# A change to a kernel

A Trainium2 kernel in Tile for eight cores. Each change is traced through the code before it is run; then its result is given, and at the end why.

## The inputs

From the reference program:

~~~python
kernel_name = 'mk_recurrent_d1_jaxref_r4_9e49bf'
~~~

The reference program's inputs, by name, type and shape, before any split over the cores:

~~~text
L0_attn_hidden_states: bfloat16 [4, 512, 512]
L0_attn_slope_rate: bfloat16 [16, 1, 1]
L0_attn_w_qkv: bfloat16 [6144, 512]
L0_attn_w_gate: bfloat16 [2048, 512]
L0_attn_w_out: bfloat16 [512, 2048]
L0_attn_norm_w: bfloat16 [2048]
L0_ffn_router_weight: bfloat16 [64, 512]
L0_ffn_router_bias: bfloat16 [64]
L0_ffn_expert_bias: bfloat16 [64, 512]
~~~

## The kernel

This version passes the check below.

~~~python
import concourse.bass as bass
import concourse.tile as tile
from concourse import mybir
from concourse.libnrt import (
    PhysicalAddress,
    get_dma_mask_from_physical,
    logical_to_physical_core_id,
)
from concourse.masks import make_identity
BF = mybir.dt.bfloat16
F32 = mybir.dt.float32
ACT = mybir.ActivationFunctionType
ALU = mybir.AluOpType
AX = mybir.AxisListType
POOL = mybir.EngineType.Pool
NH = 8
NT = 4
LN_EPS = 1e-5
RMS_EPS = 1e-6
def input_shard_spec():
    return {
        "L0_attn_hidden_states": (("core_a", "core_b"), None, None),
        "L0_attn_slope_rate": ("hbm", None, None),
        "L0_attn_w_qkv": ("hbm", None),
        "L0_attn_w_gate": ("hbm", None),
                "L0_attn_norm_w": ("hbm",),
            }
def _target(arm, rank):
    lg = arm.logical
    phys = logical_to_physical_core_id(
        lg - lg % 8 + rank, arm.node_id_4, trn_type="TRN2"
    )
    pa = PhysicalAddress.from_phys(phys)
    return pa, get_dma_mask_from_physical(arm.pa.phys, phys)
def kernel(tc, ins, outs):
    nc = tc.nc
    x = ins["L0_attn_hidden_states"]
    slope = ins["L0_attn_slope_rate"]
    wqkv = ins["L0_attn_w_qkv"]
    wgate = ins["L0_attn_w_gate"]
    wout = ins["L0_attn_w_out"]
    normw = ins["L0_attn_norm_w"]
    rw = ins["L0_ffn_router_weight"]
    rb = ins["L0_ffn_router_bias"]
    eb = ins["L0_ffn_expert_bias"]
    out = outs[0]
    with (
        tc.sbuf_pool(name="const", bufs=1) as cp,
        tc.sbuf_pool(name="work", bufs=2) as wp,
        tc.psum_pool(name="ps", bufs=1) as pp,
        tc.manual_schedule(),
    ):
        _body(tc, cp, wp, pp, x, slope, wqkv, wgate, wout, normw, rw, rb, eb, out)
def _body(tc, cp, wp, pp, x, slope, wqkv, wgate, wout, normw, rw, rb, eb, out):
    nc = tc.nc
    xt = cp.tile([128, NT, 512], BF, name="xt")
    slf = cp.tile([128, 8], F32, name="slf")
    nc.gpsimd.dma_start(
        out=slf[:], in_=slope.rearrange("h a b -> (a b) h").to_broadcast([128, 8])
    )
    for t in range(NT):
        eng = (nc.sync, nc.scalar)[t % 2]
        eng.dma_start(out=xt[:, t, :], in_=x[0, t * 128 : (t + 1) * 128, :])
    wq = cp.tile([128, NH, 4, 384], BF, name="wq")
    wg = cp.tile([128, 4, 1024], BF, name="wg")
    wo = cp.tile([128, 2 * NH, 512], BF, name="wo")
    rwt = cp.tile([128, 4, 64], BF, name="rwt")
    rwl = cp.tile([96, 512], BF, name="rwl")
    rbt = cp.tile([128, 64], BF, name="rbt")
    ebt = cp.tile([128, 512], BF, name="ebt")
    def load_head(h):
        nc.sync.dma_start(
            out=wq[:, h, :, :], in_=wqkv[h * 384 : (h + 1) * 384, :], transpose=True
        )
    def load_g(a, b):
        nc.sync.dma_start(
            out=wg[:, :, a * 128 : b * 128],
            in_=wgate[a * 128 : b * 128, :],
            transpose=True,
        )
    for h in range(2):
        nc.sync.dma_start(
            out=wq[:, h, :, 256:384],
            in_=wqkv[h * 384 + 256 : h * 384 + 384, :],
            transpose=True,
        )
    def load_qk(h):
        nc.sync.dma_start(
            out=wq[:, h, :, 0:256],
            in_=wqkv[h * 384 : h * 384 + 256, :],
            transpose=True,
        )
    load_qk(0)
    load_g(0, 2)
    load_qk(1)
    load_head(2)
    load_g(2, 4)
    load_head(3)
    load_head(4)
    wo_src = []
    def load_wo(a):
        if a == 0:
            hb = nc.sync.partition_id() & 1
            wo_src.append(nc.sync.snap(hb * 1024))
            wo_src.append(nc.sync.snap(1024 - hb * 1024))
        nc.sync.dma_start(
            out=wo[:, a * 8 : a * 8 + 8, :],
            in_=wout[:, bass.ds(wo_src[a], 1024)],
            transpose=True,
        )
    def load_after(h):
        if h == 1:
            load_g(4, 8)
            load_head(5)
        if h == 2:
            load_head(6)
            load_head(7)
        if h in (3, 4):
            load_wo(h - 3)
    warm = cp.tile([128, 512], BF, name="warm")
    nc.vector.memset(warm[:], 0.0)
    ident = cp.tile([128, 128], BF, name="ident")
    make_identity(nc, ident[:])
    ones_col = cp.tile([128, 1], BF, name="ones_col")
    nc.vector.memset(ones_col[:], 1.0)
    wb = cp.tile([128, 2, 64], BF, name="wb")
    mhalf = cp.tile([128, 4], F32, name="mhalf")
    nc.vector.memset(mhalf[:], -0.5)
    dist = cp.tile([128, 256], F32, name="dist")
    nc.gpsimd.iota(
        dist[:, 0:128],
        pattern=[[-1, 128]],
        base=0,
        channel_multiplier=1,
        allow_small_or_imprecise_dtypes=True,
    )
    nc.gpsimd.iota(
        dist[:, 128:256],
        pattern=[[-1, 128]],
        base=-1,
        channel_multiplier=0,
        allow_small_or_imprecise_dtypes=True,
    )
    kdd = cp.tile([128, 1], F32, name="kdd")
    nc.vector.tensor_copy(kdd[:], dist[:, 127:128])
    nc.vector.tensor_scalar_min(dist[:, 0:128], dist[:, 0:128], 0.0)
    primed = cp.tile([128, 1], F32, name="primed")
    nc.scalar.activation(primed[:], mhalf[:, 0:1], ACT.Exp)
    nc.gpsimd.dma_start(out=rwl[0:64, :], in_=rw[:, :])
    nc.gpsimd.dma_start(
        out=rwl[64:72, 0:128], in_=normw.rearrange("(h e) -> h e", e=128)
    )
    ps_warm = pp.tile([128, 512], F32, name="ps_warm", tag="sc", bufs=3)
    for i in range(9):
        if i == 5:
            pid_pe = nc.tensor.snap(nc.tensor.partition_id() & 1)
            own_pe = nc.tensor.snap(pid_pe * 256)
        nc.tensor.matmul(
            ps_warm[:], lhsT=warm[:, 0:128], rhs=warm[:], start=True, stop=True
        )
    st = cp.tile([128, NT, 6], F32, name="st")
    mv = cp.tile([128, NT, 2], F32, name="mv")
    rstd = cp.tile([128, NT], F32, name="rstd")
    ve = cp.tile([128, NT], F32, name="ve")
    xn = cp.tile([128, NT, 512], BF, name="xn")
    xnt = cp.tile([128, 4, 512], BF, name="xnt")
    mk = cp.tile([128, NH, 256], BF, name="mk")
    l128 = cp.tile([128, 8], F32, name="l128")
    kdec = cp.tile([128, 8], F32, name="kdec")
    nwh = cp.tile([128, 8], F32, name="nwh")
    def stats(t):
        nc.vector.bn_stats(out=st[:, t, :], in_=xt[:, t, :])
    def aggr(t):
        nc.vector.bn_aggr(out=mv[:, t, :], in_=st[:, t, :])
    def root(t):
        if t == 1:
            nc.gpsimd.tensor_scalar(
                ve[:, 1:2], vs1[:], 1.0 / 512, LN_EPS, op0=ALU.mult, op1=ALU.add
            )
        else:
            nc.vector.tensor_scalar(
                ve[:, t : t + 1], mv[:, t, 1:2], LN_EPS, None, op0=ALU.add
            )
        nc.gpsimd.tensor_tensor(
            out=rstd[:, t : t + 1],
            in0=ve[:, t : t + 1],
            in1=mhalf[:, 0:1],
            op=ALU.pow,
        )
    nm1 = cp.tile([128, 1], F32, name="nm1")
    vs1 = cp.tile([128, 1], F32, name="vs1")
    junk = cp.tile([128, 512], BF, name="junk")
    def stats_act():
        nc.scalar.activation(
            junk[:], xt[:, 1, :], ACT.Copy, scale=-1.0 / 512, accum_out=nm1[:]
        )
        nc.scalar.activation(
            junk[:], xt[:, 1, :], ACT.Square, bias=nm1[:], accum_out=vs1[:]
        )
    def apply(t):
        nc.vector.tensor_scalar(
            xn[:, t, :],
            xt[:, t, :],
            nm1[:] if t == 1 else mv[:, t, 0:1],
            rstd[:, t : t + 1],
            op0=ALU.add if t == 1 else ALU.subtract,
            op1=ALU.mult,
        )
    def trans(t):
        ps_x = pp.tile([128, 4, 128], BF, name="ps_x", tag="proj", bufs=3)
        for k in range(4):
            nc.tensor.transpose(
                ps_x[:, k, :], xn[:, t, k * 128 : (k + 1) * 128], ident[:]
            )
        return ps_x
    def evac(t, ps_x):
        if t >= 2:
            nc.vector.tensor_copy(xnt[:, :, t * 128 : (t + 1) * 128], ps_x[:])
        else:
            nc.scalar.copy(xnt[:, :, t * 128 : (t + 1) * 128], ps_x[:])
    def mk_exp(h):
        nc.scalar.activation(
            mk[:, h, 0:256], dist[:], ACT.Exp, scale=slf[:, h : h + 1]
        )
    def mk_fix(h):
        nc.gpsimd.affine_select(
            out=mk[:, h, 0:128],
            in_=mk[:, h, 0:128],
            pattern=[[1, 128]],
            compare_op=ALU.is_ge,
            fill=0.0,
            base=0,
            channel_multiplier=-1,
        )
    vv = cp.tile([128, NT, NH, 128], BF, name="vv")
    qT = cp.tile([128, NH, 512], BF, name="qT")
    kT = cp.tile([128, NH, 512], BF, name="kT")
    gw = cp.tile([128, NH, 512], BF, name="gw")
    hT = cp.tile([128, 2, 6, 256], BF, name="hT")
    hL = cp.tile([128, 2, 2, 256], BF, name="hL")
    sq = cp.tile([128, NH, 512], BF, name="sq")
    def v_part(ps, p, u, i):
        t = 2 * u + i
        for k in range(4):
            nc.tensor.matmul(
                ps[:, i, :, :],
                lhsT=xnt[:, k, t * 128 : (t + 1) * 128],
                rhs=wq[:, 2 * p : 2 * p + 2, k, 256:384],
                start=(k == 0),
                stop=(k == 3),
            )
    def v_tile(tag="proj"):
        return pp.tile([128, 2, 2, 128], F32, name="ps_v", tag=tag, bufs=3)
    def v_head(h):
        ps = pp.tile([128, NT, 128], F32, name="ps_v", tag="proj", bufs=3)
        for t in range(NT):
            for k in range(4):
                nc.tensor.matmul(
                    ps[:, t, :],
                    lhsT=xnt[:, k, t * 128 : (t + 1) * 128],
                    rhs=wq[:, h, k, 256:384],
                    start=(k == 0),
                    stop=(k == 3),
                )
        nc.scalar.activation(vv[:, :, h, :], ps[:], ACT.Silu)
    def v_act(p, u, ps):
        nc.scalar.activation(
            vv[:, 2 * u : 2 * u + 2, 2 * p : 2 * p + 2, :], ps[:], ACT.Silu
        )
    def proj(w):
        ps = pp.tile([128, 512], F32, name="ps_p", tag="proj", bufs=3)
        for k in range(4):
            nc.tensor.matmul(
                ps[:], lhsT=w(k), rhs=xnt[:, k, :], start=(k == 0), stop=(k == 3)
            )
        return ps
    def proj_k(h):
        ps = proj(lambda k: wq[:, h, k, 128:256])
        nc.scalar.activation(kT[:, h, :], ps[:], ACT.Silu)
    def proj_q(h):
        ps = proj(lambda k: wq[:, h, k, 0:128])
        nc.scalar.activation(qT[:, h, :], ps[:], ACT.Silu)
    def qk(h):
        proj_k(h)
        proj_q(h)
    def gate_mm(h):
        ps = proj(lambda k: wg[:, k, h * 128 : (h + 1) * 128])
        tg = wp.tile([128, 512], F32, name="tg")
        nc.scalar.activation(tg[:], ps[:], ACT.Tanh, scale=0.5)
        return tg
    def gate_w(h, tg):
        nc.vector.tensor_scalar(
            gw[:, h, :], tg[:], 1.0, nwh[:, h : h + 1], op0=ALU.add, op1=ALU.mult
        )
    def gate(h):
        gate_w(h, gate_mm(h))
    stats_act()
    mk_exp(0)
    stats(0)
    aggr(0)
    root(0)
    root(1)
    stats(2)
    xs = [None] * NT
    apply(0)
    xs[0] = trans(0)
    evac(0, xs[0])
    mk_exp(1)
    aggr(2)
    root(2)
    stats(3)
    aggr(3)
    root(3)
    ps_r = pp.tile([128, 4, 72], BF, name="ps_r", tag="misc", bufs=2)
    for k in range(4):
        n = 72 if k == 0 else 64
        nc.tensor.transpose(
            ps_r[:, k, 0:n],
            rwl[0:n, k * 128 : (k + 1) * 128],
            ident[0:n, 0:n],
        )
    v0 = v_tile("sc")
    v_part(v0, 0, 0, 0)
    for t in (1, 2, 3):
        apply(t)
        xs[t] = trans(t)
        if t == 1:
            evac(1, xs[1])
    evac(2, xs[2])
    evac(3, xs[3])
    v_part(v0, 0, 0, 1)
    v1 = v_tile("sc")
    v_part(v1, 0, 1, 0)
    v_part(v1, 0, 1, 1)
    nc.scalar.activation(l128[:], slf[:], ACT.Exp, scale=-128.0)
    nc.scalar.activation(kdec[:], slf[:], ACT.Exp, scale=kdd[:])
    mk_exp(2)
    nc.vector.tensor_copy(rwt[:], ps_r[:, :, 0:64])
    nc.vector.tensor_scalar(nwh[:], ps_r[:, 0, 64:72], 0.5, None, op0=ALU.mult)
    pid_v = nc.vector.snap(nc.vector.partition_id() & 1)
    own_v = nc.vector.snap(pid_v * 2)
    for h in range(3, NH):
        mk_exp(h)
    nc.gpsimd.dma_start(
        out=rbt[:], in_=rb.rearrange("(a e) -> a e", a=1).to_broadcast([128, 64])
    )
    for h in range(NH):
        mk_fix(h)
    for t in range(2):
        nc.gpsimd.dma_start(out=ebt[t * 64 : t * 64 + 64, :], in_=eb[:, :])
    qk(0)
    ps_l = pp.tile([128, 2, 64], F32, name="ps_l", tag="misc", bufs=2)
    for t in range(2):
        for k in range(4):
            nc.tensor.matmul(
                ps_l[:, t, :],
                lhsT=xnt[:, k, bass.ds(own_pe + t * 128, 128)],
                rhs=rwt[:, k, :],
                start=(k == 0),
                stop=(k == 3),
            )
    mx = cp.tile([128, 2], F32, name="mx")
    lg = cp.tile([128, 2, 64], F32, name="lg")
    for t in range(2):
        nc.vector.tensor_add(lg[:, t, :], ps_l[:, t, :], rbt[:])
    nc.vector.reduce_max(mx[:], lg[:], axis=AX.X)
    nc.vector.tensor_scalar(mx[:], mx[:], -0.5, None, op0=ALU.mult)
    th = cp.tile([128, 2, 64], F32, name="th")
    den = cp.tile([128, 2, 64], F32, name="den")
    ex = cp.tile([128, 2, 64], F32, name="ex")
    se = cp.tile([128, 2], F32, name="se")
    rs = cp.tile([128, 2], F32, name="rs")
    sw = cp.tile([128, 2], F32, name="sw")
    m8 = cp.tile([128, 2, 8], F32, name="m8")
    rest = cp.tile([128, 2, 64], F32, name="rest")
    wbt = cp.tile([128, 128], BF, name="wbt")
    gg = cp.tile([128, 2, 512], BF, name="gg")
    def router_tanh():
        for t in range(2):
            nc.scalar.activation(
                th[:, t, :],
                lg[:, t, :],
                ACT.Tanh,
                bias=mx[:, t : t + 1],
                scale=0.5,
            )
        nc.gpsimd.tensor_scalar(
            den[:], th[:], -1.0, 1.0, op0=ALU.mult, op1=ALU.add
        )
        nc.gpsimd.tensor_scalar(th[:], th[:], 1.0, None, op0=ALU.add)
    def router_exp():
        nc.vector.reciprocal(den[:], den[:])
    def router_sum():
        nc.vector.tensor_mul(ex[:], th[:], den[:])
        nc.vector.reduce_sum(se[:], ex[:], axis=AX.X)
    def router_topk():
        for t in range(2):
            nc.vector.max(out=m8[:, t, :], in_=ex[:, t, :])
            nc.vector.match_replace(
                out=rest[:, t, :],
                in_to_replace=m8[:, t, :],
                in_values=ex[:, t, :],
                imm_value=0.0,
            )
    def router_weights():
        nc.vector.reciprocal(rs[:], se[:])
        nc.vector.reduce_sum(sw[:], m8[:], axis=AX.X)
        nc.vector.tensor_mul(sw[:], sw[:], rs[:])
        nc.vector.tensor_sub(rest[:], ex[:], rest[:])
        for t in range(2):
            nc.vector.tensor_scalar(
                wb[:, t, :], rest[:, t, :], rs[:, t : t + 1], None, op0=ALU.mult
            )
    def router_tr():
        ps_w = pp.tile([128, 128], BF, name="ps_w", tag="misc", bufs=2)
        nc.tensor.transpose(ps_w[:], wb[:].rearrange("p a e -> p (a e)"), ident[:])
        nc.vector.tensor_copy(wbt[:], ps_w[:])
    def router_mm():
        ps_f = [
            pp.tile([128, 512], F32, name="ps_f", tag="misc", bufs=2) for _ in range(2)
        ]
        for t in range(2):
            nc.tensor.matmul(
                ps_f[t][:],
                lhsT=wbt[t * 64 : t * 64 + 64, :],
                rhs=ebt[t * 64 : t * 64 + 64, :],
                start=True,
                stop=True,
            )
        return ps_f
    def router_out(t, ps_f):
        fp = wp.tile([128, 512], F32, name="fp")
        nc.vector.scalar_tensor_tensor(
            fp[:],
            xn[:, bass.ds(own_v + t, 1), :].rearrange("p a f -> p (a f)"),
            sw[:, t : t + 1],
            ps_f[t][:],
            op0=ALU.mult,
            op1=ALU.add,
        )
        return fp
    def router_silu(t, fp):
        nc.scalar.activation(gg[:, t, :], fp[:], ACT.Silu)
    def ktr(h):
        ps = pp.tile([128, 3, 128], BF, name="ps_k", tag="sc", bufs=3)
        for j in range(3):
            nc.tensor.transpose(
                ps[:, j, :], kT[:, h, j * 128 : (j + 1) * 128], ident[:]
            )
        kd = wp.tile([128, 3, 128], BF, name="kd")
        nc.scalar.activation(kd[:], ps[:], ACT.Copy, scale=kdec[:, h : h + 1])
        return kd
    def ktd(h):
        kr = wp.tile([128, 3, 128], BF, name="kr")
        nc.sync.dma_start(out=kr[:], in_=kT[:, h, 0:384], transpose=True)
        load_after(h)
        return kr
    def kd_scale(h, kr):
        kd = wp.tile([128, 3, 128], BF, name="kds")
        nc.vector.tensor_scalar(kd[:], kr[:], kdec[:, h : h + 1], None, op0=ALU.mult)
        return kd
    def scores(h):
        qd = wp.tile([128, 3, 128], BF, name="qd")
        nc.vector.tensor_tensor(
            out=qd[:],
            in0=qT[:, h, 128:512].rearrange("p (a f) -> p a f", a=3),
            in1=mk[:, h : h + 1, 128:256].to_broadcast([128, 3, 128]),
            op=ALU.mult,
        )
        ps = pp.tile([128, 4, 128], F32, name="ps_a", tag="sc", bufs=3)
        for j in range(4):
            nc.tensor.matmul(
                ps[:, j, :],
                lhsT=kT[:, h, j * 128 : (j + 1) * 128],
                rhs=qT[:, h, j * 128 : (j + 1) * 128],
                start=True,
                stop=True,
            )
        pt = wp.tile([128, 4, 128], BF, name="pt")
        nc.vector.tensor_tensor(
            out=pt[:],
            in0=ps[:],
            in1=mk[:, h : h + 1, 0:128].to_broadcast([128, 4, 128]),
            op=ALU.mult,
        )
        return pt, qd
    def states(h, kd):
        ps = pp.tile([128, 3, 128], F32, name="ps_kv", tag="sc", bufs=3)
        for j in range(3):
            nc.tensor.matmul(
                ps[:, j, :], lhsT=kd[:, j, :], rhs=vv[:, j, h, :], start=True, stop=True
            )
        kv = wp.tile([128, 3, 128], BF, name="kv")
        nc.vector.tensor_copy(kv[:, 0, :], ps[:, 0, :])
        for j in (1, 2):
            nc.vector.scalar_tensor_tensor(
                kv[:, j, :],
                kv[:, j - 1, :],
                l128[:, h : h + 1],
                ps[:, j, :],
                op0=ALU.mult,
                op1=ALU.add,
            )
        return kv
    def mix(dst, h, blocks):
        pt, qd = pts[h]
        for j in blocks:
            nc.tensor.matmul(
                dst(j),
                lhsT=vv[:, j, h, :],
                rhs=pt[:, j, :],
                start=(j == blocks[0]),
                stop=(j == 0),
                skip_group_check=True,
            )
        for j in blocks:
            if j > 0:
                nc.tensor.matmul(
                    dst(j),
                    lhsT=kvs[h][:, j - 1, :],
                    rhs=qd[:, j - 1, :],
                    start=False,
                    stop=True,
                    skip_group_check=True,
                )
    def av_mm(h):
        ps = pp.tile([128, 512], F32, name="ps_o", tag="proj", bufs=3)
        mix(lambda j: ps[:, j * 128 : (j + 1) * 128], h, range(4))
        return ps
    def gated(h, ps):
        nc.vector.tensor_tensor(
            out=hT[:, :, h, :],
            in0=ps[:].rearrange("p (a f) -> p a f", a=2),
            in1=gw[:, h, :].rearrange("p (a f) -> p a f", a=2),
            op=ALU.mult,
        )
    def squared(h, ps):
        nc.scalar.activation(sq[:, h, :], ps[:], ACT.Square)
    def av(h):
        ps = av_mm(h)
        gated(h, ps)
        squared(h, ps)
    sqa = cp.tile([128, 512], F32, name="sqa")
    sqb = cp.tile([128, 512], BF, name="sqb")
    def add_sq(h):
        nc.gpsimd.tensor_tensor(
            out=sqb[:] if h == 6 else sqa[:],
            in0=sq[:, 0, :] if h == 1 else sqa[:],
            in1=sq[:, h, :],
            op=ALU.add,
        )
    def sums(ps_ss, src, first):
        for t in range(NT):
            nc.tensor.matmul(
                ps_ss[:, t : t + 1],
                lhsT=src[:, t * 128 : (t + 1) * 128],
                rhs=ones_col[:],
                start=(first and t == 0),
                stop=not first,
                skip_group_check=True,
            )
    hx = cp.tile([128, NH, 256], BF, name="hx")
    ssr = cp.tile([128, NT], F32, name="ssr")
    ssb = cp.tile([128, NT], F32, name="ssb")
    PIECES = (
        (0, 0, 256),
        (0, 256, 512),
        (1, 0, 128),
        (1, 128, 256),
        (1, 256, 384),
        (1, 384, 512),
    )
    STORES = ((0, 0, 256), (0, 256, 512), (1, 0, 256), (1, 256, 512))
    stores = [cp.tile([128, 8, 256], BF, name=f"gath{i}") for i in range(4)]
    gath = stores[:2] + [
        s_[:, :, a * 128 : a * 128 + 128] for s_ in stores[2:] for a in range(2)
    ]
    is0 = nc.sync.partition_id() == 0
    RG = [list(range(8))]
    pts = {}
    kvs = {}
    fps = {}
    krs = {}
    kds = {}
    for h in range(6):
        if h > 0:
            proj_k(h)
            krs[h] = ktd(h)
            kvs[h - 1] = states(h - 1, kds[h - 1])
            proj_q(h)
            av(h - 1)
        if h == 0:
            v_act(0, 0, v0)
            v_act(0, 1, v1)
        if h == 5:
            router_tr()
        tg = gate_mm(h)
        if h == 0:
            kds[0] = ktr(0)
        pts[h] = scores(h)
        gate_w(h, tg)
        if h > 0:
            kds[h] = kd_scale(h, krs[h])
        if h > 0:
            (None, router_exp, router_sum, router_topk, router_weights, list)[h]()
        if h == 0:
            router_tanh()
        if h == 5:
            ps_f = router_mm()
            fps[0] = router_out(0, ps_f)
        if h > 0:
            v_head(h + 1)
        if h > 1:
            add_sq(h - 1)
    proj_k(6)
    kvs[5] = states(5, kds[5])
    proj_q(6)
    kd = ktr(6)
    av(5)
    probe = cp.tile([1, 8], BF, name="probe")
    nc.gpsimd.tensor_copy(probe[:], hT[0:1, 0, 5, 0:8])
    with tc.collective(
        replica_groups=RG,
        shared_outs=[hx[:], ssr[:]] + [g_[:] for g_ in stores],
        sems=9,
    ) as cc:
        def send(*parts):
            for arm in tc.SwitchCoreId([POOL], n=256):
                rank = arm.logical % 8
                pa, mask = _target(arm, rank ^ 1)
                for dst, src, sem in parts:
                    cc.remote_dma(
                        dst,
                        src(rank),
                        remote_sem=cc.sems[sem],
                        pid=pa.pnc,
                        routing_id=pa.rid,
                        dma_engine_mask=mask,
                    )
        def heads(lo, hi, sem):
            if lo >= 6:
                src = lambda rank: hL[:, 1 - rank % 2, lo - 6 : hi - 6, :]
                return hx[:, lo:hi, :], src, sem
            return hx[:, lo:hi, :], lambda rank: hT[:, 1 - rank % 2, lo:hi, :], sem
        def send_heads(lo, hi, sem):
            send(heads(lo, hi, sem))
        ys = {}
        def oproj(i, heads, src, first=False, last=False):
            t, f0, f1 = PIECES[i]
            ps = ys[i][:, 0 : f1 - f0]
            for n, h in enumerate(heads):
                if src == "own":
                    g_, hh = (hT, h) if h < 6 else (hL, h - 6)
                    lhsT = g_[
                        :, bass.ds(pid_pe, 1), hh, t * 128 : (t + 1) * 128
                    ].rearrange("p a f -> p (a f)")
                    w = wo[:, h, f0:f1]
                else:
                    lhsT = hx[:, h, t * 128 : (t + 1) * 128]
                    w = wo[:, 8 + h, f0:f1]
                nc.tensor.matmul(
                    ps,
                    lhsT=lhsT,
                    rhs=w,
                    start=(first and n == 0),
                    stop=(last and n == len(heads) - 1),
                    skip_group_check=True,
                )
        send(heads(0, 2, 0), heads(2, 4, 0), heads(4, 6, 0))
        tg = gate_mm(7)
        router_silu(0, fps[0])
        fps[1] = router_out(1, ps_f)
        pts[6] = scores(6)
        add_sq(5)
        v_head(7)
        router_silu(1, fps[1])
        kvs[6] = states(6, kd)
        gate_w(7, tg)
        qk(7)
        kd = ktr(7)
        ys[0] = pp.tile([128, 512], F32, name="ps_y0", tag="sc", bufs=3)
        o6 = av_mm(6)
        squared(6, o6)
        o6n = cp.tile([128, 512], F32, name="o6n")
        nc.scalar.activation(o6n[:], o6[:], ACT.Copy, scale=nwh[:, 6:7])
        add_sq(6)
        cc.wait_inc(cc.sems[0], 48, acquire=[hx[:, 0:6, :]])
        oproj(0, range(2), "prt", first=True)
        pts[7] = scores(7)
        kvs[7] = states(7, kd)
        tg6 = gate_mm(6)
        oproj(0, range(2, 6), "prt")
        nc.vector.scalar_tensor_tensor(
            hL[:, :, 0, :],
            tg6[:].rearrange("p (a f) -> p a f", a=2),
            1.0,
            o6n[:].rearrange("p (a f) -> p a f", a=2),
            op0=ALU.add,
            op1=ALU.mult,
        )
        o7 = [
            pp.tile([128, 256], F32, name="ps_o7", tag="misc", bufs=2) for _ in range(2)
        ]
        for a in range(2):
            mix(
                lambda j: o7[a][:, (j - 2 * a) * 128 : (j - 2 * a + 1) * 128],
                7,
                range(2 * a, 2 * a + 2),
            )
            nc.scalar.activation(
                sq[:, 7, a * 256 : a * 256 + 256], o7[a][:], ACT.Square
            )
        for a in range(2):
            nc.vector.tensor_tensor(
                out=hL[:, a, 1, :],
                in0=o7[a][:],
                in1=gw[:, 7, a * 256 : a * 256 + 256],
                op=ALU.mult,
            )
        oproj(0, range(4), "own")
        ps_ss = pp.tile([128, 8], F32, name="ps_ss", tag="sc", bufs=3)
        sums(ps_ss, sqb, True)
        sums(ps_ss, sq[:, 7, :], False)
        nc.vector.tensor_scalar(
            ssb[:],
            ps_ss[:, 0:NT],
            1.0 / 2048,
            0.5 * RMS_EPS,
            op0=ALU.mult,
            op1=ALU.add,
        )
        send((ssr[:], lambda rank: ssb[:], 2), heads(6, 8, 1))
        ys[1] = pp.tile([128, 512], F32, name="ps_y1", tag="sc", bufs=3)
        oproj(0, (4, 5), "own")
        oproj(1, range(6), "prt", first=True)
        oproj(0, (6, 7), "own")
        oproj(1, range(2), "own")
        cc.wait_inc(cc.sems[1], 16, acquire=[hx[:, 6:8, :]])
        cc.wait_inc(cc.sems[2], 16, acquire=[ssr[:]])
        tot = cp.tile([128, 2], F32, name="tot")
        rr = [cp.tile([128, 1], F32, name=f"rr{t}") for t in range(2)]
        own2 = bass.ds(own_v, 2)
        nc.vector.tensor_add(tot[:], ssb[:, own2], ssr[:, own2])
        for t in range(2):
            nc.gpsimd.tensor_tensor(
                out=rr[t][:],
                in0=tot[:, t : t + 1],
                in1=mhalf[:, 0:1],
                op=ALU.pow,
            )
        oproj(0, (6, 7), "prt", last=True)
        oproj(1, range(2, 8), "own")
        oproj(1, (6, 7), "prt", last=True)
        for i in range(2, 6):
            ys[i] = pp.tile(
                [128, 512],
                F32,
                name=f"ps_y{i}",
                tag="proj" if i < 5 else "misc",
                bufs=3 if i < 5 else 2,
            )
        for i in range(2, 6):
            oproj(i, range(8), "own", first=True)
            oproj(i, range(8), "prt", last=True)
        for i, (t, f0, f1) in enumerate(PIECES):
            t1 = wp.tile([128, f1 - f0], BF, name=f"t1{f1 - f0}")
            nc.vector.scalar_tensor_tensor(
                t1[:],
                ys[i][:, 0 : f1 - f0],
                rr[t][:],
                gg[:, t, f0:f1],
                op0=ALU.mult,
                op1=ALU.mult,
            )
            nc.vector.tensor_tensor(
                out=gath[i][:, 0, :],
                in0=t1[:],
                in1=xt[:, bass.ds(own_v + t, 1), f0:f1].rearrange("p a f -> p (a f)"),
                op=ALU.add,
            )
        for arm in tc.SwitchCoreId([POOL], n=256):
            rank = arm.logical % 8
            pa, mask = _target(arm, 0)
            for i in range(len(PIECES)):
                if rank == 0:
                    cc.wait_inc(cc.sems[3 + i], 80, acquire=[gath[i][:, 1:8, :]])
                else:
                    cc.remote_dma(
                        gath[i][:, rank, :],
                        gath[i][:, 0, :],
                        remote_sem=cc.sems[3 + i],
                        pid=pa.pnc,
                        routing_id=pa.rid,
                        dma_engine_mask=mask,
                    )
        ov = out.rearrange("b (h t p) f -> t p (b h) f", h=2, t=2)
        for i, (t, f0, f1) in enumerate(STORES):
            nc.sync.dma_start(out=ov[t, :, :, f0:f1], in_=stores[i][:], cond=is0)
~~~

## The check

Each version is built for the chip and then run in the instruction-level simulator with its race detector on. The run must end, and the outputs must be finite and agree with the reference within bounds. A version can fail by a data race, a semaphore race, a deadlock, NaN or inf, wrong values, a read of memory that it has not written, or a refusal by the build. The simulator fills memory that was never written with NaN and refuses most reads of bytes that still belong to an earlier tile. Tile gives a tile its slot at its first write; tiles of one tag take their slots in the order in which the code first writes them, while other ready work may be reordered; a deadlock over slots is found when the kernel is built. The race detector takes semaphore waits and drains, with what follows from them, as order. Queue order serves between TensorE's matmuls and transposes, except in the row-tile case below; on another engine it does not order a compute instruction's write after an earlier compute instruction's read, whatever the distance. It also counts as data races, when nothing orders them, two engines on one PSUM bank and 32-partition quadrant, reads included; two matmuls from different row tiles of one tiling mode into one bank and quadrant; and two Pool instructions in which different Q7 cores both read or both write the same 16 partitions, the cores being counted from each operand's start partition. A wait on an engine's compute instruction covers its earlier compute instructions. Most reads of SBUF or PSUM bytes last written under another tensor's name are refused, padding included.

## Change 1, to the kernel above

~~~diff
--- before.py
+++ after.py
@@ -126,6 +126,8 @@
     wb = cp.tile([128, 2, 64], BF, name="wb")
     mhalf = cp.tile([128, 4], F32, name="mhalf")
     nc.vector.memset(mhalf[:], -0.5)
+    epst = cp.tile([128, 1], F32, name="epst")
+    nc.vector.memset(epst[:], LN_EPS)
     dist = cp.tile([128, 256], F32, name="dist")
     nc.gpsimd.iota(
         dist[:, 0:128],
@@ -145,7 +147,7 @@
     nc.vector.tensor_copy(kdd[:], dist[:, 127:128])
     nc.vector.tensor_scalar_min(dist[:, 0:128], dist[:, 0:128], 0.0)
     primed = cp.tile([128, 1], F32, name="primed")
-    nc.scalar.activation(primed[:], mhalf[:, 0:1], ACT.Exp)
+    nc.scalar.activation(primed[:], epst[:], ACT.Ln)
     nc.gpsimd.dma_start(out=rwl[0:64, :], in_=rw[:, :])
     nc.gpsimd.dma_start(
         out=rwl[64:72, 0:128], in_=normw.rearrange("(h e) -> h e", e=128)
@@ -172,21 +174,21 @@
         nc.vector.bn_stats(out=st[:, t, :], in_=xt[:, t, :])
     def aggr(t):
         nc.vector.bn_aggr(out=mv[:, t, :], in_=st[:, t, :])
-    def root(t):
-        if t == 1:
-            nc.gpsimd.tensor_scalar(
-                ve[:, 1:2], vs1[:], 1.0 / 512, LN_EPS, op0=ALU.mult, op1=ALU.add
-            )
-        else:
-            nc.vector.tensor_scalar(
-                ve[:, t : t + 1], mv[:, t, 1:2], LN_EPS, None, op0=ALU.add
-            )
+    def root_pool(t):
+        nc.vector.tensor_scalar(
+            ve[:, t : t + 1], mv[:, t, 1:2], LN_EPS, None, op0=ALU.add
+        )
         nc.gpsimd.tensor_tensor(
             out=rstd[:, t : t + 1],
             in0=ve[:, t : t + 1],
             in1=mhalf[:, 0:1],
             op=ALU.pow,
         )
+    def root_act(lo, hi, var, scale):
+        nc.scalar.activation(
+            ve[:, lo:hi], var, ACT.Ln, bias=epst[:], scale=scale
+        )
+        nc.scalar.activation(rstd[:, lo:hi], ve[:, lo:hi], ACT.Exp, scale=-0.5)
     nm1 = cp.tile([128, 1], F32, name="nm1")
     vs1 = cp.tile([128, 1], F32, name="vs1")
     junk = cp.tile([128, 512], BF, name="junk")
@@ -214,19 +216,23 @@
             )
         return ps_x
     def evac(t, ps_x):
-        if t >= 2:
+        if t % 2:
             nc.vector.tensor_copy(xnt[:, :, t * 128 : (t + 1) * 128], ps_x[:])
         else:
             nc.scalar.copy(xnt[:, :, t * 128 : (t + 1) * 128], ps_x[:])
-    def mk_exp(h):
-        nc.scalar.activation(
-            mk[:, h, 0:256], dist[:], ACT.Exp, scale=slf[:, h : h + 1]
-        )
-    def mk_fix(h):
+    dsl = cp.tile([128, NH, 256], F32, name="dsl")
+    def mk_scale(lo, hi):
+        for h in range(lo, hi):
+            nc.gpsimd.tensor_scalar(
+                dsl[:, h, :], dist[:], slf[:, h : h + 1], None, op0=ALU.mult
+            )
+    def mk_exp(lo, hi):
+        nc.scalar.activation(mk[:, lo:hi, :], dsl[:, lo:hi, :], ACT.Exp)
+    def mk_fix(lo, hi):
         nc.gpsimd.affine_select(
-            out=mk[:, h, 0:128],
-            in_=mk[:, h, 0:128],
-            pattern=[[1, 128]],
+            out=mk[:, lo:hi, 0:128],
+            in_=mk[:, lo:hi, 0:128],
+            pattern=[[0, hi - lo], [1, 128]],
             compare_op=ALU.is_ge,
             fill=0.0,
             base=0,
@@ -295,22 +301,16 @@
     def gate(h):
         gate_w(h, gate_mm(h))
     stats_act()
-    mk_exp(0)
     stats(0)
     aggr(0)
-    root(0)
-    root(1)
+    root_pool(0)
+    mk_scale(0, 4)
+    root_act(1, 2, vs1[:], 1.0 / 512)
     stats(2)
-    xs = [None] * NT
-    apply(0)
-    xs[0] = trans(0)
-    evac(0, xs[0])
-    mk_exp(1)
+    stats(3)
     aggr(2)
-    root(2)
-    stats(3)
     aggr(3)
-    root(3)
+    root_act(2, 4, mv[:, 2:4, 1:2].rearrange("p a b -> p (a b)"), 1.0)
     ps_r = pp.tile([128, 4, 72], BF, name="ps_r", tag="misc", bufs=2)
     for k in range(4):
         n = 72 if k == 0 else 64
@@ -319,33 +319,36 @@
             rwl[0:n, k * 128 : (k + 1) * 128],
             ident[0:n, 0:n],
         )
+    xs = []
+    for t in range(NT):
+        apply(t)
+        xs.append(trans(t))
+        if t == 0:
+            evac(0, xs[0])
+        if t == 2:
+            evac(2, xs[2])
+    evac(1, xs[1])
+    evac(3, xs[3])
     v0 = v_tile("sc")
     v_part(v0, 0, 0, 0)
-    for t in (1, 2, 3):
-        apply(t)
-        xs[t] = trans(t)
-        if t == 1:
-            evac(1, xs[1])
-    evac(2, xs[2])
-    evac(3, xs[3])
     v_part(v0, 0, 0, 1)
     v1 = v_tile("sc")
     v_part(v1, 0, 1, 0)
     v_part(v1, 0, 1, 1)
+    mk_exp(0, 4)
     nc.scalar.activation(l128[:], slf[:], ACT.Exp, scale=-128.0)
     nc.scalar.activation(kdec[:], slf[:], ACT.Exp, scale=kdd[:])
-    mk_exp(2)
     nc.vector.tensor_copy(rwt[:], ps_r[:, :, 0:64])
     nc.vector.tensor_scalar(nwh[:], ps_r[:, 0, 64:72], 0.5, None, op0=ALU.mult)
     pid_v = nc.vector.snap(nc.vector.partition_id() & 1)
     own_v = nc.vector.snap(pid_v * 2)
-    for h in range(3, NH):
-        mk_exp(h)
+    mk_exp(4, 8)
     nc.gpsimd.dma_start(
         out=rbt[:], in_=rb.rearrange("(a e) -> a e", a=1).to_broadcast([128, 64])
     )
-    for h in range(NH):
-        mk_fix(h)
+    mk_scale(4, 8)
+    mk_fix(0, 4)
+    mk_fix(4, 8)
     for t in range(2):
         nc.gpsimd.dma_start(out=ebt[t * 64 : t * 64 + 64, :], in_=eb[:, :])
     qk(0)
~~~

### Trace

1. Hunks in order.
 - Hunk 1 adds `epst` [128,1] F32 and its memset.
 - Hunk 2 makes `primed` an `ACT.Ln` of `epst`.
 - Hunk 3 replaces `root` by `root_pool` (VectorE add, Pool pow) and `root_act` (ScalarE Ln, then Exp with scale -0.5), writing columns of `ve` and `rstd`.
 - Hunk 4 sends odd t of `evac` to VectorE and even t to ScalarE. It adds `dsl` [128,8,256] F32, `mk_scale` (Pool, writes `dsl`), a ranged `mk_exp` (ScalarE, reads `dsl`, writes `mk`) and a ranged `mk_fix`.
 - Hunk 5 reorders the layernorm head and calls `mk_scale(0, 4)`.
 - Hunk 6 reorders apply/trans/evac (tag "proj", 3 bufs), and places `mk_exp(0, 4)`, `mk_exp(4, 8)`, `mk_scale(4, 8)`, `mk_fix(0, 4)`, `mk_fix(4, 8)`. No semaphore of the collective changes.

2. `epst`: does anything read it before its memset? `nc.vector.memset(epst[:], LN_EPS)` precedes `nc.scalar.activation(primed[:], epst[:], ACT.Ln)` in the code, and ln(1e-5) is about -11.5, finite. The two engines get a semaphore from Tile, since the write is traced first. Closed by the memset.

3. `root_pool(0)`: `ve[:, 0:1]` is written on VectorE from `mv[:, 0, 1:2]` after `aggr(0)`, and Pool raises it to -0.5 with `mhalf`. Both operands are written. `root_act(1, 2, vs1[:], 1.0 / 512)`: `vs1` comes from `stats_act()`, called first; the sum of centred squares times 1/512 plus `epst` is the variance plus eps. Ln, then Exp of -0.5 times it, gives the reciprocal root. Column 1 of `ve` and `rstd` is written before `apply(1)` reads it. The old Pool scaling for t=1 disappears together with its consumer, so no wait is orphaned.

4. `root_act(2, 4, mv[:, 2:4, 1:2].rearrange("p a b -> p (a b)"), 1.0)`: rows 2 and 3 of `mv` are written by `aggr(2)` and `aggr(3)`, two lines above. The view has steps of 2 elements and b has count 1, so the merge is one dim of [2, 2]; an ordinary strided read. Whether the builder accepts a merge over a count-1 dim with such a step is not visible in the printed lines. The output `ve[:, 2:4]` is [128,2], the same count.

5. Ln and Exp alternate on ScalarE. The Trainium skill's ScalarE: Activation LUTs page names a set holding exp and ln, and says loads are placed by the compiler before any function that needs one; at worst this costs time. The loose ulp budget for exp is far below a bf16 step after normalisation.

6. Slots of "proj" over t = 0..3. `trans(0)`, `trans(1)`, `trans(2)` take the three slots; `trans(3)` needs the slot of `xs[0]`. Is that slot freed by code written earlier? `evac(0, xs[0])` runs in the loop at t=0 on ScalarE, whose earlier instructions (`stats_act`, both `root_act`) depend only on loads and on VectorE instructions written earlier. So no cycle. At t=2, `evac(2, xs[2])` is on ScalarE, and `evac(1)`, `evac(3)` on VectorE follow `apply(3)`. The next "proj" users are the projections of `qk(0)`, after all four evacuations. No deadlock appears.

7. "sc" tag: `ps_warm`, `v0`, `v1` take three slots, as their order stays. `v_part(v0, 0, 0, 0)` reads `xnt` for t=0, and t=1 is read by the next part; `evac(0)` and `evac(1)` are both written in the code before. Closed by `evac(1, xs[1])` standing above `v0 = v_tile("sc")`.

8. `mk_scale(0, 4)` trips: h=0 writes `dsl[:, 0, :]` from `dist` and `slf[:, 0:1]`; h=1, 2, and last h=3 writes `dsl[:, 3, :]`. `dist` has been written by two iotas and clamped. The Pool operands all start at partition 0, so each Q7 core touches only its own 16 partitions. `slf` is loaded by DMA at the top. `mk_exp(0, 4)` comes later and reads `dsl[:, 0:4, :]`: written. The values are slope times nonpositive distances in fp32, as the old scale operand formed.

9. `mk_exp(4, 8)`: who has written `dsl[:, 4:8, :]` when it is traced? The order in hunk 6 is `mk_exp(4, 8)`, then the `rbt` DMA, then `mk_scale(4, 8)`. The call is `nc.scalar.activation(mk[:, lo:hi, :], dsl[:, lo:hi, :], ACT.Exp)` with lo=4, hi=8. The only writers of `dsl` are the loop `for h in range(lo, hi)` in `mk_scale`; before this point it has run only with (0, 4), h = 0, 1, 2, 3. Elements 1024..2047 of each partition's `dsl` row have no writer.

10. Could the later `mk_scale(4, 8)` still be ordered ahead of the read? Dependencies come from the access history in code order, so the read traced first becomes a read that the later write must wait for. The Pool write at h=4 therefore waits for ScalarE's Exp; the order is forced the wrong way, on every schedule. This also rules out a race as the form of the fault, since the pair is ordered.

11. Could those bytes hold something useful? `dsl` is a "const" tile with its own tag and one buffer, first written by `mk_scale(0, 4)`; no earlier tile shares its slot. Bytes 4096..8191 of the tile are memory never written, which the simulator fills with NaN. Were the read let through, Exp of it would make `mk[:, 4:8, :]` NaN, and `scores(4)` would then multiply by `mk[:, 4, ...]` and spread it to heads 4 to 7.

12. Remaining places. `mk_fix(0, 4)`: the pattern `[[0, 4], [1, 128]]` matches [128, 4, 128]; the value is column minus partition, kept at 0 or more, as in the single-head form. `mk_fix(4, 8)` follows the Exp that fills `mk`, though on spoiled data; fill 0.0 repairs only the positions below the diagonal. Space: `dsl` adds 8 KiB per partition. The large tiles (`wq` 24 KiB, `wo` 16 KiB, stores 16 KiB, seven 8 KiB tiles and the rest) come to about 180 KiB, well below about 208.

13. Weighing: one certain fault, the Exp over `dsl[:, 4:8, :]` before its only writer. It is met in the preamble, before any collective. The read of unwritten memory is the first event, and NaN in `mk` could only come after it, if the read were let through, so G ranks above E. The count-1 merge of step 4 is a weaker possibility of a build refusal. The forecast is a failure by reading memory that was never written.

Verdict before the run: it reads memory that it has not written, or goes out of bounds (chance of passing: 3 in 100).

### Result

The version read memory that it had not written, or went out of bounds.

~~~text
concourse.bass_interp.WorkerFailure: Worker process crashed during simulation: 1 (exit code 1), 2 (exit code 1), 3 (exit code 1), 4 (exit code 1), 5 (exit code 1), 6 (exit code 1), 7 (exit code 1), 8 (exit code 1)
Worker 1 raised RuntimeError: Attempt to read data for sbuf tensor dsl_177 (id: 37) accessed memory that's uninitialized
(The other workers' errors are in this exception's `raised`, and on stderr.)
~~~

## Trying a fix

Steps 9 to 11 of the trace found this fault. The message's uninitialized `dsl_177` is the tile `dsl`, read by `mk_exp(4, 8)` before `mk_scale(4, 8)`; `mk_scale(0, 4)` covers only heads 0 to 3. The repair has to trace the second scaling before that Exp.

~~~diff
--- before.py
+++ after.py
@@ -343,9 +343,9 @@
     pid_v = nc.vector.snap(nc.vector.partition_id() & 1)
     own_v = nc.vector.snap(pid_v * 2)
+    mk_scale(4, 8)
     mk_exp(4, 8)
     nc.gpsimd.dma_start(
         out=rbt[:], in_=rb.rearrange("(a e) -> a e", a=1).to_broadcast([128, 64])
     )
-    mk_scale(4, 8)
     mk_fix(0, 4)
     mk_fix(4, 8)
~~~

Each half of `dsl` is now written before its Exp, and each `mk_fix` still follows the Exp of its range. The four scalings read only `dist` and `slf`, so the Exp waits for Pool work that waits for nothing later. No tile is added, so the space is unchanged. The remaining risk is a fault in values or in the merged `mv` view that the first read hid; the build already accepted that view, which leaves the risk small. Chance of passing: 90 in 100.

The patched version passed the check.

The run confirms that the order of the two calls was the fault and that no second one hid behind it; the patched version was not run on a chip. The patch cures it and keeps the whole change. It gives up the chance for the `rbt` DMA to be issued from the Pool queue ahead of the second four scalings. Calling `mk_scale(0, 8)` at the first place would also serve.

## Why change 1 failed

The deciding rule comes from Tile's tracking of accesses in code order: a read traced first makes a later write wait for it, so no schedule feeds the Exp. Before the change, `mk_exp` read `dist` with `scale=slf[:, h : h + 1]`, so there was no intermediate tile to miss.

A chip would be harmed by the same code: ScalarE would take Exp of whatever bytes the slot held, and `scores` multiplies by `mk` for heads 4 to 7. Not run.

The trace in hindsight. The forecast was right, and step 9 decided it, with step 10 excluding a rescue by reordering. One detail of step 11 is false: "`scores(4)` would then multiply by `mk[:, 4, ...]` and spread it to heads 4 to 7". `scores(4)` reads only head 4's mask; heads 5, 6 and 7 would be spoiled by their own calls `scores(5)`, `scores(6)` and `scores(7)`, since `mk_exp(4, 8)` fills all four rows.

Step 4 left open whether the builder takes the `rearrange` over a count-1 dimension; the run reached simulation, so the build accepted it. That also settles the slot questions of steps 6 and 7. The patched version's pass bears out that the trace had no second fault to find.

To carry over. When a change splits one instruction into a producer and a consumer over ranges and moves the calls, list for each consumer call the ranges its producer has already written above it in code order, because Tile makes a later-written producer wait for the read instead of feeding it.
